# A change to a kernel

A Trainium2 kernel in Tile for eight cores. Each change is traced through the code before it is run; then its result is given, and at the end why.

## The inputs

From the reference program:

~~~python
kernel_name = 'mk_seq_preln_d2_jaxref_r8_e3ba84'
~~~

The reference program's inputs, by name, type and shape, before any split over the cores:

~~~text
L0_attn_x: bfloat16 [16, 512, 128]
L0_attn_Wq: bfloat16 [128, 128]
L0_attn_bq: bfloat16 [128]
L0_attn_Wk: bfloat16 [128, 128]
L0_attn_bk: bfloat16 [128]
L0_attn_Wv: bfloat16 [128, 128]
L0_attn_bv: bfloat16 [128]
L0_attn_Wo: bfloat16 [128, 128]
L0_attn_bo: bfloat16 [128]
L0_attn_m: bfloat16 [16]
L0_ffn_gate_w: bfloat16 [8, 128]
L0_ffn_gate_bias: bfloat16 [8]
L0_ffn_w1: bfloat16 [8, 128, 128]
L0_ffn_w3: bfloat16 [8, 128, 128]
L0_ffn_w2: bfloat16 [8, 128, 128]
L0_ffn_sw1: bfloat16 [256, 128]
L0_ffn_sw3: bfloat16 [256, 128]
L0_ffn_sw2: bfloat16 [128, 256]
L1_attn_Wq: bfloat16 [128, 128]
L1_attn_Wk: bfloat16 [128, 128]
L1_attn_Wv: bfloat16 [128, 128]
L1_attn_Wo: bfloat16 [128, 128]
L1_ffn_norm_weight: bfloat16 [128]
L1_ffn_router_weight: bfloat16 [16, 128]
L1_ffn_router_bias: bfloat16 [16]
L1_ffn_fc1_weight: bfloat16 [16, 512, 128]
L1_ffn_fc1_bias: bfloat16 [16, 512]
L1_ffn_fc2_weight: bfloat16 [16, 128, 512]
L1_ffn_fc2_bias: bfloat16 [16, 128]
~~~

## The kernel

This version passes the check below. Parts that the changes do not touch are left out, as marked.

~~~python
import math
import concourse.bass as bass
import concourse.tile as tile
from concourse import mybir
from concourse.libnrt import PhysicalAddress, get_dma_mask_from_physical, logical_to_physical_core_id
F32 = mybir.dt.float32
BF = mybir.dt.bfloat16
AF = mybir.ActivationFunctionType
ALU = mybir.AluOpType
AX = mybir.AxisListType
GROUPS = [list(range(8))]
NT = 8
C = 32
# ... lines 14 to 17 left out
def kernel(tc, ins, outs):
    nc = tc.nc
    out = outs[0]
    V, S, G, T = nc.vector, nc.scalar, nc.gpsimd, nc.tensor
    import contextlib
    with contextlib.ExitStack() as st:
        cst = st.enter_context(tc.sbuf_pool(name="cst", bufs=1))
        wk = st.enter_context(tc.sbuf_pool(name="wk", bufs=2))
        dram = st.enter_context(tc.tile_pool(name="dram", bufs=1, space=bass.MemoryType.DRAM))
        psA = st.enter_context(tc.psum_pool(name="psA", bufs=2))
        psB = st.enter_context(tc.psum_pool(name="psB", bufs=2))
        psO = st.enter_context(tc.psum_pool(name="psO", bufs=2))
        def po(dt=F32):
            return psO.tile([128, 512] if dt == F32 else [128, 1024], dt, name="po")
        def pa():
            return psA.tile([128, 2, 512], F32, name="pa")
        def pb(dt=F32, shape=None):
            t = psB.tile([128, 512] if dt == F32 else [128, 1024], dt, name="pb")
            return t
# ... lines 37 to 88 left out
        onesf = cst.tile([128, 128], F32, name="onesf")
# ... lines 90 to 103 left out
        def consts2():
# ... lines 105 to 121 left out
            q4 = cst.tile([128, 4], F32, name="q4")
# ... lines 123 to 157 left out
        def tr_psum(srcs, wide=False):
            p = psA.tile([128, 2048], BF, name="pa") if wide else pb(BF)
            for i, s in enumerate(srcs):
                T.transpose(out=p[:, i * 128:(i + 1) * 128], in_=s, identity=ident[:])
            return p[:, 0:len(srcs) * 128].rearrange("p (n f) -> p n f", n=len(srcs))
# ... lines 163 to 182 left out
        f1T = cst.tile([128, 64, 128], BF, name="f1T", tag="f1T")
# ... lines 184 to 191 left out
        def expert_weights(lo, hi, on_act, wide=False):
            for c in range(lo, hi):
                for fn, fT in zip(fns.pop(c), (f1T, f2T)):
                    p = psA.tile([128, 2048], BF, name="pa") if wide == "both" or (wide and fT is f1T) else pb(BF)
                    for i in range(8):
                        T.transpose(out=p[:, i * 128:(i + 1) * 128], in_=fn[:, i, :], identity=ident[:])
                        if i == 3:
                            yield
                    src = p[:, 0:1024].rearrange("p (n f) -> p n f", n=8)
                    if on_act:
                        S.copy(out=fT[:, 8 * c:8 * c + 8, :], in_=src)
                    else:
                        V.tensor_copy(fT[:, 8 * c:8 * c + 8, :], src)
                    if fT is f2T and c + 2 < 8:
                        load_weights(c + 2)
                    yield
# ... lines 208 to 211 left out
        qk = cst.tile([128, NT, 256], BF, name="qk", tag="qk")
# ... lines 213 to 219 left out
        def lin_attn(s):
            sl = slice(4 * s, 4 * s + 4)
# ... lines 222 to 254 left out
            S.copy(out=qT[:, sl, :], in_=tr_psum([qk[:, 4 * s + t, 0:128] for t in range(4)]))
            yield
            p2 = po()
# ... lines 258 to 261 left out
            p3 = po()
            for t in range(4):
                T.matmul(p3[:, t * 128:(t + 1) * 128], lhsT=qT[:, 4 * s + t, :], rhs=mm[:], start=True, stop=True)
            V.tensor_tensor(out=x1[:, sl, :], in0=p3[:].rearrange("p (t d) -> p t d", t=4), in1=x1[:, sl, :], op=ALU.add)
            yield
        s16 = cst.tile([16, 1], F32, name="s16")
        def head_scale():
# ... lines 269 to 271 left out
            V.tensor_scalar(s16[:], s16[:], 1.0, None, ALU.add)
# ... lines 273 to 275 left out
        with tc.manual_schedule(engines=man):
            warm = po()
# ... lines 278 to 283 left out
        triu, trius, iota1, frac, m16p, kvmask, bmb, q4 = consts2()
        lw = l0_weights()
        y1 = cst.tile([128, NT, 128], F32, name="y1", tag="y1")
        y1Tl = cst.tile([128, NT, 128], BF, name="y1Tl", tag="y1Tf")
        y1T = cst.tile([128, NT, 128], BF, name="y1T")
        gB = [cst.tile([128, 8, 4, 128], BF, name="gB%d" % s, tag="gB%d" % s) for s in range(2)]
        gd = dram.tile([2, 8, 4, 128], BF, name="gd")
        x2 = cst.tile([128, NT, 128], F32, name="x2")
# ... lines 292 to 296 left out
        def gate_w():
# ... lines 298 to 300 left out
            gwp = pb(BF)
# ... lines 302 to 304 left out
        def gate_front(s):
            sl = slice(4 * s, 4 * s + 4)
            yield from ln_parts(y1[:, sl, :], x1[:, sl, :], 1.0, 1e-5, True, True)
            if s == 0:
                gps.append(po())
            gp = gps[0]
            p = pb()
            for t in range(4):
                T.transpose(out=p[:, t * 128:(t + 1) * 128], in_=y1[:, 4 * s + t, :], identity=identf[:])
            S.copy(out=y1T[:, sl, :], in_=p[:].rearrange("p (t d) -> p t d", t=4))
            V.tensor_tensor(out=y1Tl[:, sl, :], in0=p[:].rearrange("p (t d) -> p t d", t=4), in1=y1T[:, sl, :], op=ALU.subtract)
# ... lines 316 to 320 left out
        def gate_back():
            gp = gps[0]
            gl = wk.tile([128, NT, 8], F32, name="gl")
            g1 = wk.tile([128, NT], F32, name="g1")
            gpv = gp[:, 0:64].rearrange("p (t e) -> p t e", e=8)
            bc = lambda a: a[:].unsqueeze(2).to_broadcast([128, NT, 8])
            V.tensor_reduce(out=g1[:], in_=gpv, axis=AX.X, op=ALU.max)
# ... lines 328 to 331 left out
            g2 = wk.tile([128, NT], F32, name="g2")
            V.tensor_reduce(out=g2[:], in_=gl[:], axis=AX.X, op=ALU.add)
            V.reciprocal(g2[:], g2[:])
            V.tensor_tensor(out=gl[:], in0=gl[:], in1=bc(g2), op=ALU.mult)
            sb = wk.tile([128, NT, 8], F32, name="sb")
            V.tensor_tensor(out=sb[:], in0=gl[:], in1=gbias[:].unsqueeze(1).to_broadcast([128, NT, 8]), op=ALU.add)
            V.tensor_reduce(out=g1[:], in_=sb[:], axis=AX.X, op=ALU.max)
            eq = wk.tile([128, NT, 8], F32, name="eq")
            V.tensor_tensor(out=eq[:], in0=sb[:], in1=bc(g1), op=ALU.is_ge)
            V.scalar_tensor_tensor(out=eq[:], in0=eq[:], scalar=-1e30, in1=sb[:], op0=ALU.mult, op1=ALU.add)
            V.tensor_reduce(out=g2[:], in_=eq[:], axis=AX.X, op=ALU.max)
            V.tensor_tensor(out=eq[:], in0=sb[:], in1=bc(g2), op=ALU.is_ge)
            for s in range(2):
                V.tensor_tensor(out=gg[:, 0, s, :, :].rearrange("p e t -> p t e"), in0=eq[:, 4 * s:4 * s + 4, :], in1=gl[:, 4 * s:4 * s + 4, :], op=ALU.mult)
            gtp = pb(BF)
# ... lines 347 to 356 left out
        def moe0():
            accs, yvs, hs = [], [], {}
            for s in range(2):
                yvs.append(y1T[:, 4 * s:4 * s + 4, :].rearrange("p t f -> p (t f)"))
            def second(s, e):
                h = hs.pop((s, e))
                for t in range(4):
                    T.matmul(accs[s][:, t * 128:(t + 1) * 128], lhsT=h[:, t * 128:(t + 1) * 128], rhs=w2T[:, e, :], start=(e == 0 and t == 0), stop=(e == 9), skip_group_check=True)
                if e == 9:
                    sl = slice(4 * s, 4 * s + 4)
                    V.tensor_tensor(out=x2[:, sl, :], in0=accs[s][:].rearrange("p (t d) -> p t d", t=4), in1=x1[:, sl, :], op=ALU.add)
# ... lines 368 to 370 left out
            def bcast(n):
                p = pb()
                for t in range(4):
                    T.matmul(p[:, t * 128:(t + 1) * 128], lhsT=ident[:, 4 * (n - 4) + t:4 * (n - 4) + t + 1].to_broadcast([128, 128]), rhs=gT[:], start=True, stop=True)
# ... lines 375 to 386 left out
            def front(n):
                s, e = units[n]
                if 9 <= n < 14 and n % 3 == 0:
                    a, b = pb(), pb()
                else:
                    p = pa()
# ... lines 393 to 402 left out
            def back(n):
                p, sa = sas.pop(n)
                h = wk.tile([128, 512], BF, name="h", bufs=4)
                hs[units[n]] = h
                V.tensor_tensor(out=h[:], in0=p[:], in1=sa[:], op=ALU.mult)
# ... lines 408 to 410 left out
            accs.extend([po(), po()])
            bcast(4)
            back(0)
            front(2)
            bcast(5)
            back(1)
            gated(4)
            front(3)
            second(*units[0])
            back(2)
# ... lines 421 to 423 left out
            second(*units[1])
            back(3)
            yield
            gated(6)
            for n in range(4, 20):
# ... lines 429 to 434 left out
                back(n)
                gated(n + 3)
                second(*units[n - 2])
                yield units[n]
            second(*units[-2])
            second(*units[-1])
            yield (1, 10)
        y2 = cst.tile([128, NT, 128], BF, name="y2", tag="qkv")
# ... lines 443 to 445 left out
        x3 = cst.tile([128, NT, 128], F32, name="x3")
        isc = 1.0 / math.sqrt(8.0)
        kms = {}
        def attn_in(s, gap=0):
            sl = slice(4 * s, 4 * s + 4)
            cp = S.copy if s == 0 else V.tensor_copy
            for _ in ln_parts(y2[:, sl, :], x2[:, sl, :], 1.0, 1e-5):
                yield
                yield from idle(gap)
            cp(out=y2T[:, s, :].rearrange("d (p t) -> d t p", t=4), in_=tr_psum([y2[:, 4 * s + t, :] for t in range(4)]))
            yield
            yield from idle(gap)
            p = pb()
            T.matmul(p[:], lhsT=waT[:, 1, :], rhs=y2T[:, s, :], start=True, stop=True)
            cp(out=k1T[:, s, :], in_=p[:])
            p = pb()
# ... lines 462 to 464 left out
            p = pb()
            for t in range(4):
                T.matmul(p[:, t * 128:(t + 1) * 128], lhsT=y2T[:, s, t * 128:(t + 1) * 128], rhs=waT[:, 2, :], start=True, stop=True)
            cp(out=va[:, sl, :, 0:8], in_=p[:].rearrange("p (t h d) -> p t h d", t=4, d=8))
# ... lines 469 to 476 left out
        def causal(dg, n):
            G.affine_select(out=dg, in_=dg, pattern=([[0, n]] if n > 1 else []) + [[1, 128]], compare_op=ALU.is_ge, fill=0.0, base=0, channel_multiplier=-1)
        def score_unit(s, r, j, km, grp):
            p = pa()
            if j < 4:
# ... lines 482 to 487 left out
                if (s, r, j) == (1, 3, 3):
                    V.tensor_tensor(out=dg, in0=dg, in1=triu[:].unsqueeze(1).to_broadcast([128, 2, 128]), op=ALU.mult)
# ... lines 490 to 492 left out
                grp.append(pt)
            else:
# ... lines 495 to 499 left out
                grp.append(pk)
# ... lines 501 to 511 left out
        def bound(s):
            q2 = []
            for i, src in enumerate((k1T, q1T)):
                q2.append(wk.tile([128, 512], BF, name="q2", tag="xg", bufs=4))
# ... lines 516 to 520 left out
            for i in range(2):
                p = pb()
                T.matmul(p[:], lhsT=bmb[:], rhs=q2[i][:], start=True, stop=True)
                V.tensor_reduce(out=bq[:, 2 * s + i:2 * s + i + 1], in_=p[:], axis=AX.X, op=ALU.max)
# ... lines 525 to 530 left out
        def bound_flag():
            okm = wk.tile([128, 1], BF, name="okm")
            V.tensor_tensor(out=okm[:], in0=okp[:, 0:1], in1=okp[:, 1:2], op=ALU.mult)
            p = pb()
            T.matmul(p[0:1, 0:1], lhsT=okm[:], rhs=ones[:, 0:1], start=True, stop=True)
            V.tensor_scalar(flA[:], p[0:1, 0:1], 127.5, None, ALU.is_lt)
            yield
        o1s = [cst.tile([128, 4, 16, 8], BF, name="o1%d" % s) for s in range(2)]
        def norm(s, oa, lo, hi):
            n = hi - lo
            pvs = []
            for i in range(2):
# ... lines 543 to 545 left out
                pvs.append((pv, rc))
            for i, (pv, rc) in enumerate(pvs):
                V.tensor_tensor(out=o1s[s][:, 2 * i:2 * i + 2, lo:hi, :], in0=pv[:, :, :, 0:8], in1=rc[:, :, 0:n].unsqueeze(3).to_broadcast([128, 2, n, 8]), op=ALU.mult)
        def attn_proj(s, o1, gap=0):
            sl = slice(4 * s, 4 * s + 4)
            o1T = wk.tile([128, 4, 128], BF, name="o1T")
            V.tensor_copy(o1T[:], tr_psum([o1[:, t, :, :].rearrange("p h d -> p (h d)") for t in range(4)]))
            yield
            yield from idle(gap)
            p = pb()
            for t in range(4):
                T.matmul(p[:, t * 128:(t + 1) * 128], lhsT=o1T[:].rearrange("c q f -> c (q f)").rearrange("c (p t) -> c t p", t=4)[:, t, :], rhs=waT[:, 3, :], start=True, stop=True)
            V.tensor_tensor(out=x3[:, sl, :], in0=p[:].rearrange("p (t d) -> p t d", t=4), in1=x2[:, sl, :], op=ALU.add)
            yield
        xn = cst.tile([128, NT, 128], BF, name="xn", tag="y0")
        xnT = cst.tile([128, NT, 128], BF, name="xnT", tag="y0T")
        lg = cst.tile([128, 16, NT], F32, name="lg")
        eg = cst.tile([128, NT, 16], F32, name="eg")
        pos = cst.tile([128, NT, 16], BF, name="pos")
        XE = cst.tile([128, 16, 4, C], BF, name="XE")
        OH = cst.tile([128, NT, 4, C, 4], BF, name="OH", tag="gB0")
# ... lines 567 to 571 left out
        rowmask = cst.tile([128, 1], F32, name="rowmask")
        steps = cst.tile([128, ROUNDS + 1], F32, name="steps")
        def router_consts():
            bp = pb(BF)
# ... lines 576 to 585 left out
            rp = pb(BF)
# ... lines 587 to 593 left out
            V.tensor_reduce(out=rss[:], in_=rsq[:], axis=AX.X, op=ALU.add)
            yield
            rpp = pb()
# ... lines 597 to 599 left out
            V.tensor_reduce(out=rmx[:], in_=rpp[0:1, 0:16], axis=AX.X, op=ALU.max)
            yield
            V.tensor_scalar(rmx[:], rmx[:], 128.0 * 1.05, 1e-30, ALU.mult, ALU.add)
            rr = cst.tile([1, 1], F32, name="rr")
            G.tensor_tensor(out=rr[:], in0=rmx[:], in1=chalf[0:1, :], op=ALU.pow)
            yield
            rbp = pb()
            T.matmul(rbp[:, 0:1], lhsT=onesf[0:1, :], rhs=rr[:], start=True, stop=True)
            yield
            V.tensor_copy(steps[:, 0:1], rbp[:, 0:1])
            for r in range(1, ROUNDS + 1):
                V.tensor_scalar(steps[:, r:r + 1], steps[:, 0:1], 2.0 * float(K + 1) ** -r, None, ALU.mult)
# ... lines 612 to 618 stand in the diff
                V.tensor_scalar(fws[:, r - 1, :], frac[:], steps[:, r + 1:r + 2], None, ALU.mult)
            V.tensor_tensor(out=fws[:, 0, :], in0=fws[:, 0, :], in1=steps[:, 0:1].to_broadcast([128, K + 1]), op=ALU.add)
            V.tensor_scalar(cand0[:], frac[:], steps[:, 1:2], steps[:, 0:1], ALU.mult, ALU.add)
            V.tensor_reduce(out=hm[:], in_=identf[0:32, 0:32].rearrange("p (h e) -> p h e", h=2), axis=AX.X, op=ALU.add)
            V.tensor_tensor(out=sel16[:], in0=identf[0:32, 0:16], in1=identf[0:32, 16:32], op=ALU.add)
            V.tensor_reduce(out=rowmask[:], in_=identf[:].rearrange("p (b r) -> p b r", b=4)[:, :, 31], axis=AX.X, op=ALU.add)
            yield
        def route(s, gap=0):
            sl = slice(4 * s, 4 * s + 4)
            lnp = ln_parts(xn[:, sl, :], x3[:, sl, :], 1.0 + 1e-5, 1e-10, True, lag=True)
            next(lnp)
            yield
            yield from idle(gap)
            next(lnp)
# ... lines 633 to 637 left out
        def route_logits(s):
            if s:
                p = pb(BF)
# ... lines 641 to 645 left out
            else:
                V.tensor_copy(xnT[:, 0:4, :], tr_psum([xn[:, t, :] for t in range(4)]))
            yield
            sl = slice(4 * s, 4 * s + 4)
            p = pb()
# ... lines 651 to 653 left out
            (S.copy if s else V.tensor_copy)(out=lg[:, :, sl], in_=p[:, 0:64].rearrange("p (t e) -> p e t", t=4))
            if s:
                yield
        def softmax_weights(s):
            sl = slice(4 * s, 4 * s + 4)
            lb = wk.tile([128, 4, 16], F32, name="lb")
            V.tensor_tensor(out=lb[:], in0=lg[:, :, sl].rearrange("p e t -> p t e"), in1=rbias[:].unsqueeze(1).to_broadcast([128, 4, 16]), op=ALU.add)
# ... lines 661 to 663 left out
            V.tensor_reduce(out=lm[:], in_=lb[:], axis=AX.X, op=ALU.max)
            if s:
                yield
            V.tensor_tensor(out=lb[:], in0=lb[:], in1=lm[:].unsqueeze(2).to_broadcast([128, 4, 16]), op=ALU.subtract)
            yield
            if s:
                for t in range(4):
                    G.tensor_tensor(out=eg[:, 4 + t, :], in0=ebase[:].to_broadcast([128, 16]), in1=lb[:, t, :], op=ALU.pow)
                    yield
            else:
                S.activation(eg[:, sl, :], lb[:], AF.Exp)
        def slots(s, gap=0):
            sl = slice(4 * s, 4 * s + 4)
            lt = po() if s else pb()
# ... lines 678 to 699 left out
            V.tensor_scalar(st_[:], lt, m8[:, C - 1:C], None, ALU.is_ge)
            V.tensor_tensor(out=m8x[:, s, :, :], in0=m8.unsqueeze(1).to_broadcast([32, 2, C]), in1=hm[:].unsqueeze(2).to_broadcast([32, 2, C]), op=ALU.mult)
# ... lines 702 to 704 left out
            p = (po if s else pb)(BF)
# ... lines 706 to 710 left out
            p = po() if s else pb()
# ... lines 712 to 714 left out
            pv_ = pos[:, sl, :].rearrange("p (h i) e -> p i h e", i=2)
            for i in range(2):
                V.scalar_tensor_tensor(out=pv_[:, i, :, :], in0=p[:, 32 * i:32 * i + 32].rearrange("p (h e) -> p h e", h=2), scalar=1.0,
                                       in1=sl_[:, i, :].rearrange("p (h e) -> p h e", h=2), op0=ALU.add, op1=ALU.mult)
            yield
        def one_hot_rows(s):
            sl = slice(4 * s, 4 * s + 4)
            for t in range(4 * s, 4 * s + 4):
                V.tensor_tensor(out=OH[:, t, :, :, :], in0=pos[:, t, :].rearrange("p (g j) -> p g j", j=4).unsqueeze(2).to_broadcast([128, 4, C, 4]),
                                in1=iota1[:].unsqueeze(1).to_broadcast([128, 4, C, 4]), op=ALU.is_equal)
                yield
            V.scalar_tensor_tensor(out=pos[:, sl, :], in0=pos[:, sl, :], scalar=float(C), in1=pos[:, sl, :], op0=ALU.is_le, op1=ALU.mult)
        def oh(t, g):
            return OH[:, t, g, :, :].rearrange("p c j -> p (c j)")
        def gathers(s):
            for q in (2 * s, 2 * s + 1):
                p = pa()[:, 0, :]
# ... lines 732 to 735 left out
        OHT = cst.tile([128, NT, 4, 128], BF, name="OHT", tag="gB1")
        def one_hots(s):
            for t in range(4 * s, 4 * s + 4):
                S.copy(out=OHT[:, t, :, :], in_=tr_psum([oh(t, g) for g in range(4)]))
                yield
        def one_hots2(t):
            p = tr_psum([oh(t + i, g) for i in range(2) for g in range(4)], True)
            S.copy(out=OHT[:, t:t + 2, :, :].rearrange("p t g f -> p (t g) f"), in_=p)
# ... lines 744 to 746 left out
        def wa_weights():
            S.copy(out=waT[:], in_=tr_psum([wan[:, i, :] for i in range(4)]))
# ... lines 749 to 752 left out
        with tc.manual_schedule(engines=man):
            rcg = router_consts()
            ew = chain(expert_weights(0, 1, True, True), expert_weights(1, 2, True))
            def steps_(*gs):
                for g in gs:
                    next(g, None)
                    yield
            weave(chain(lin_attn(0), gate_front(0)), chain(lin_attn(1), gate_front(1)), chain(residual(), late_consts()), chain(idle(2), lw, gate_w(), wa_weights()), chain(idle(8), steps_(ew, ew)),
                  chain(idle(5), steps_(rcg), idle(1), steps_(rcg, rcg, rcg, rcg)))
            gb = gate_back()
            next(gb)
            next(rcg, None)
            m = moe0()
            for _ in range(2):
                next(ew)
            next(m)
            next(rcg, None)
            for _ in range(2):
                next(ew)
            weave(gb)
            next(rcg, None)
            next(m)
            weave(rcg, ew)
            fill = expert_weights(2, 7, False)
            side, bd = attn_in(0), bound(0)
            for s, e in m:
                if s == 1 and e in (4, 6, 7, 8):
                    next(side)
                if (s, e) == (1, 8):
                    next(bd)
# ... lines 783 to 789 left out
        with tc.manual_schedule(engines=man2):
# ... lines 791 to 794 left out
            def do_pv():
                s, r, j = queue.pop(0)[1]
                if r == 0 and j == 0:
                    oas[s] = [po(), po()]
# ... lines 799 to 807 left out
            for n, (s, r, j) in enumerate(units):
# ... lines 809 to 816 left out
                if j < 4:
                    queue.append((n + (5 if (s, r) == (1, 0) and j == 0 else 2 if r == 3 else 3), (s, r, j)))
# ... lines 819 to 823 left out
                next(side, None)
                if n >= 15:
                    next(fill, None)
            while queue:
                do_pv()
                next(side, None)
# ... lines 830 to 832 left out
            S.preload_act_table(AF.Gelu)
            next(g0)
            next(pr)
            next(g0)
            next(pr)
        def safe_attention(s):
            o1 = o1s[s]
            with tc.For_i(0, 16, 1) as h:
                hd = bass.ds(h, 1)
                km = wk.tile([128, 512], BF, name="km1", tag="sa", bufs=3)
                V.tensor_scalar(km[:], k1T[:, s, :], m16p[:, hd], None, ALU.mult)
                for qt in range(4):
                    n = (qt + 1) * 128
                    p = pa()
# ... lines 847 to 849 left out
                    G.affine_select(out=sc[:, n - 128:n], in_=sc[:, n - 128:n], pattern=[[-1, 128]], compare_op=ALU.is_ge, fill=-1e30, base=0, channel_multiplier=1)
                    nm = wk.tile([128, 1], F32, name="nm")
                    V.tensor_reduce(out=nm[:], in_=sc[:, 0:n], axis=AX.X, op=ALU.max)
                    V.tensor_scalar(nm[:], nm[:], -1.0, None, ALU.mult)
                    pq = wk.tile([128, 512], BF, name="pq", tag="xg", bufs=4)
                    S.activation(pq[:, 0:n], sc[:, 0:n], AF.Exp, bias=nm[:, 0:1])
                    pt = wk.tile([128, 512], BF, name="pt", tag="h", bufs=4)
                    V.tensor_copy(pt[:, 0:n].rearrange("p (k f) -> p k f", f=128), tr_psum([pq[:, k * 128:(k + 1) * 128] for k in range(qt + 1)]))
                    p2 = pb()[:, 0:9]
                    for kt in range(qt + 1):
                        T.matmul(p2, lhsT=pt[:, kt * 128:(kt + 1) * 128], rhs=va[:, 4 * s + kt, hd, :].rearrange("p h d -> p (h d)"), start=(kt == 0), stop=(kt == qt))
                    rc = wk.tile([128, 1], F32, name="rc1")
                    V.reciprocal(rc[:], p2[:, 8:9])
                    V.tensor_scalar(o1[:, qt, hd, :].rearrange("p h d -> p (h d)"), p2[:, 0:8], rc[:, 0:1], None, ALU.mult)
# ... lines 864 to 873 left out
        def fc1(s, g):
            p = f1p[(s, g)] = pa()
            for i in range(2):
                e0 = 4 * g + 2 * i
                T.matmul(p[:, i, :].rearrange("p (a s) -> p a s", a=8), lhsT=b1n[:], rhs=ident[:, 4 * e0:4 * e0 + 8].unsqueeze(2).to_broadcast([128, 8, 64]), start=True, stop=False, skip_group_check=True)
                for k in range(8):
                    T.matmul(p[:, i, k * 64:(k + 1) * 64], lhsT=f1T[:, 4 * e0 + k, :], rhs=XE[:, e0 + k // 4, 2 * s:2 * s + 2, :].rearrange("p q s -> p (q s)"), start=False, stop=True, skip_group_check=True)
                yield
        def gelu(s, g):
            hh = hhs[(s, g)] = wk.tile([128, 4, 4, 64], BF, name="hh", tag="PT", bufs=9)
            S.activation(hh[:].rearrange("p e f s -> p (e f s)"), f1p.pop((s, g))[:].rearrange("p a b -> p (a b)"), AF.Gelu)
        def second(s, g):
            hh = hhs.pop((s, g))
            p = pb()
            T.matmul(p[:, 0:256], lhsT=b2n[:], rhs=esel[:, 4 * g:4 * g + 4, 0:64], start=True, stop=False, skip_group_check=True)
            for e in range(4):
                for f in range(4):
                    T.matmul(p[:, e * 64:(e + 1) * 64], lhsT=f2T[:, 16 * g + 4 * e + f, :], rhs=hh[:, e, f, :], start=False, stop=(f == 3), skip_group_check=True)
            yq = yqs[(s, g)] = wk.tile([128, 2, C, 4], BF, name="yq", bufs=4)
            S.copy(out=yq[:], in_=p[:, 0:256].rearrange("p (e q s) -> p q s e", e=4, q=2))
        def back(s, g, cp=None):
            yq = yqs.pop((s, g))
# ... lines 896 to 905 stand in the diff
            V.tensor_copy(lsb[:], p[:, 0:16])
        def exchange(dst, src, **pattern):
            with tc.collective(replica_groups=GROUPS, shared_outs=[dst], sems=1) as cc:
                (recv,) = cc.sems
                inc = cc.remote_dma_broadcast_einops(dst, src, remote_sem=recv, **pattern)
                cc.wait_inc(recv, inc, acquire=[dst])
        def search():
            cand = cand0[:].unsqueeze(1).to_broadcast([128, 2, K + 1])
            base = fws[:, 0, :].unsqueeze(1).to_broadcast([128, 2, K + 1])
            def compare(e, cand):
                ge = wk.tile([128, K, 8], BF, name="ge", tag="f2k")
                V.tensor_tensor(out=ge[:], in0=DL[:, :, e].unsqueeze(1).to_broadcast([128, K, 8]), in1=cand[:, e, 1:K + 1].unsqueeze(2).to_broadcast([128, K, 8]), op=ALU.is_ge)
# ... lines 918 to 920 left out
            om = wk.tile([128, 1], F32, name="om")
            ov = wk.tile([128, 8, 2], F32, name="ov")
            for r in range(ROUNDS):
                new = wk.tile([128, 2, K + 1], F32, name="cand")
                for e in range(2):
                    pc = po()
# ... lines 927 to 930 left out
                    V.tensor_scalar(ok[:], pc[:, 0:K], 512.0, 0.0, ALU.is_ge, ALU.add, accum_out=nk[:])
                    if e == 0 and 0 < r < ROUNDS - 1:
                        bt = wk.tile([128, 2, K + 1], F32, name="base")
                        V.tensor_tensor(out=bt[:], in0=fws[:, r, :].unsqueeze(1).to_broadcast([128, 2, K + 1]), in1=cand[:, :, 0:1].to_broadcast([128, 2, K + 1]), op=ALU.add)
                        base = bt[:]
                    if r == ROUNDS - 1:
                        V.scalar_tensor_tensor(out=thr[:, e:e + 1], in0=nk[:], scalar=steps[:, r + 1:r + 2], in1=cand[:, e, 0:1], op0=ALU.mult, op1=ALU.add)
                        yield
                        continue
                    if (r, e) == (2, 1):
                        V.tensor_reduce(out=om[:], in_=ov[:].rearrange("p r e -> p (r e)"), axis=AX.X, op=ALU.max)
                    V.scalar_tensor_tensor(out=new[:, e, :], in0=nk[:].to_broadcast([128, K + 1]), scalar=steps[:, r + 1:r + 2], in1=base[:, e, :], op0=ALU.mult, op1=ALU.add)
# ... lines 943 to 949 stand in the diff
        sel = cst.tile([128, NT, 16], F32, name="sel")
        gf = cst.tile([128, NT, 16], F32, name="gf")
        gn = cst.tile([128, NT, 16], BF, name="gn")
        gsl = cst.tile([128, 16], F32, name="gsl")
        def gates():
# ... lines 955 to 961 stand in the diff
                V.tensor_reduce(out=gs[:, sl], in_=gf[:, sl, :], axis=AX.X, op=ALU.add)
            for sl in sls:
                V.tensor_scalar(gs[:, sl], gs[:, sl], 1e-37, None, ALU.max)
            for sl in sls:
# ... lines 966 to 990 stand in the diff
        def scaled(q, act, groups=range(4)):
            for g in groups:
                sc = gsl[:, 4 * q + g:4 * q + g + 1]
                if g in act:
                    S.activation(yts[:, g, q, :], yt[:, g, q, :], AF.Copy, scale=sc)
# ... lines 996 to 1023 stand in the diff
            gelu(0, 1)
            next(lnp)
            rl, B, sw = route_logits(1), slots(1), softmax_weights(1)
            go(ew, ew)
            second(0, 0)
            go(rl)
# ... lines 1030 to 1069 stand in the diff
            widths = wk.tile([128, 9], F32, name="widths", bufs=1)
            for r in range(9):
                V.memset(widths[:, r:r + 1], -1.0 if r == 0 else 2.0 * 8.0 ** -r)
            mx = wk.tile([128, 3], F32, name="mx", bufs=1)
            flat = Dall[:].rearrange("p r f -> p (r f)")
            V.tensor_reduce(out=mx[:, 0:1], in_=flat, axis=AX.X, op=ALU.max)
            V.tensor_reduce(out=mx[:, 1:2], in_=flat, axis=AX.X, op=ALU.min)
            V.tensor_scalar(mx[:, 1:2], mx[:, 1:2], -1.0, None, ALU.mult)
            V.tensor_tensor(out=mx[:, 2:3], in0=mx[:, 0:1], in1=mx[:, 1:2], op=ALU.max)
            p = pb()
            T.transpose(out=p[0:1, 0:128], in_=mx[:, 2:3], identity=identf[:])
            rr = wk.tile([1, 1], F32, name="rr", bufs=1)
            V.tensor_reduce(out=rr[:], in_=p[0:1, 0:128], axis=AX.X, op=ALU.max)
            p = pb()
            T.matmul(p[:, 0:1], lhsT=onesf[0:1, :], rhs=rr[:], start=True, stop=True)
# ... lines 1085 to 1087 left out
            th = wk.tile([128, 2], F32, name="th", bufs=1)
            with tc.For_i(0, 8, 1) as j:
                V.tensor_copy(Dc[:].rearrange("p e (r t) -> p e r t", t=8), Dall[:, :, bass.ds(j * 16, 16)].rearrange("p r (e t) -> p e r t", e=2))
                V.tensor_copy(th[:], steps[:, 0:1].to_broadcast([128, 2]))
                with tc.For_i(1, 9, 1) as r:
                    cd = wk.tile([128, 2, 7], F32, name="cd", bufs=1)
                    V.scalar_tensor_tensor(out=cd[:], in0=frac[:, 1:8].unsqueeze(1).to_broadcast([128, 2, 7]), scalar=steps[:, bass.ds(r, 1)], in1=th[:].unsqueeze(2).to_broadcast([128, 2, 7]), op0=ALU.mult, op1=ALU.add)
                    ge = wk.tile([128, 2, 7, 64], BF, name="ge", tag="f2k")
                    V.tensor_tensor(out=ge[:], in0=Dc[:].unsqueeze(2).to_broadcast([128, 2, 7, 64]), in1=cd[:].unsqueeze(3).to_broadcast([128, 2, 7, 64]), op=ALU.is_ge)
                    pc = pb()
                    for i in range(8):
                        T.matmul(pc[:, 0:112], lhsT=ones[:], rhs=ge[:].rearrange("p e k (a b) -> p (e k) a b", a=8)[:, :, i, :], start=(i == 0), stop=(i == 7))
                    cnt = wk.tile([128, 14], F32, name="cnt", bufs=1)
                    V.tensor_reduce(out=cnt[:], in_=pc[:, 0:112].rearrange("p (k b) -> p k b", b=8), axis=AX.X, op=ALU.add)
                    ok = wk.tile([128, 2, 7], F32, name="ok7", bufs=1)
                    nk = wk.tile([128, 2], F32, name="nk7", bufs=1)
# ... lines 1104 to 1110 stand in the diff
            gates()
            bp = pb(BF)
            T.transpose(out=bp[:, 0:64], in_=b1n[0:64, :], identity=ident[0:64, 0:64])
# ... lines 1114 to 1130 stand in the diff
                        for f in range(4):
# ... lines 1132 to 1158 stand in the diff
            output(3, scatter(3))
        pid = nc.partition_id()
        outv = out[:, :, :].rearrange("(r b) (p h t) d -> b h p r (t d)", b=2, h=2, t=2)
        fin = cst.tile([128, 4, 8, 256], BF, name="fin", tag="f1T")
        with tc.collective(replica_groups=GROUPS, shared_outs=[fin[:]], sems=4) as cc:
            for arm in tc.SwitchCoreId([mybir.EngineType.Pool], n=512):
                rank = arm.logical % 8
                dst = logical_to_physical_core_id(arm.logical - rank, arm.node_id_4, trn_type="TRN2")
                to = PhysicalAddress.from_phys(dst)
                reach = get_dma_mask_from_physical(arm.pa.phys, dst)
                lanes = [e for e in range(16) if reach >> e & 1][-8:]
                mask = sum(1 << e for e in lanes)
                for q in range(4):
                    cc.remote_dma(fin[:, q, rank, :], ob[:, 2 * q:2 * q + 2, :].rearrange("p t d -> p (t d)"),
# ... lines 1173 to 1179 left out
~~~

## The check

Each version is built for the chip and then run in the instruction-level simulator with its race detector on. The run must end, and the outputs must be finite and agree with the reference within bounds. A version can fail by a data race, a semaphore race, a deadlock, NaN or inf, wrong values, a read of memory that it has not written, or a refusal by the build. The simulator fills memory that was never written with NaN and refuses most reads of bytes that still belong to an earlier tile. Tile gives a tile its slot at its first write; tiles of one tag take their slots in the order in which the code first writes them, while other ready work may be reordered; a deadlock over slots is found when the kernel is built.

## Change 1, to the kernel above

~~~diff
--- before.py
+++ after.py
@@ -612,7 +612,7 @@
             V.tensor_scalar(steps[:, 0:1], steps[:, 0:1], -1.0, None, ALU.mult)
             yield
         cand0 = cst.tile([128, K + 1], F32, name="cand0")
-        thr = cst.tile([128, 2], F32, name="thr")
+        thr = cst.tile([128, 3], F32, name="thr")
         fws = cst.tile([128, ROUNDS - 1, K + 1], F32, name="fws")
         def list_consts():
             for r in range(1, ROUNDS):
@@ -896,10 +896,7 @@
             (cp or S.copy)(out=yt[:, g, 2 * s:2 * s + 2, :], in_=tr_psum([yq[:, q, :, :].rearrange("p s e -> p (s e)") for q in range(2)]))
         lsb = cst.tile([128, 16], F32, name="lsb")
         DL = cst.tile([128, 8, 2], F32, name="DL")
-        tha = cst.tile([128, 8, 2], F32, name="tha")
-        thm = tha[:].rearrange("p r e -> p (r e)")
-        fls = cst.tile([128, 1], F32, name="fls")
-        fla = cst.tile([128, 8, 1], F32, name="fla")
+        tha = cst.tile([128, 8, 3], F32, name="tha")
         def lists():
             p = pb()
             T.matmul(p[:, 0:16], lhsT=m8x[:].rearrange("k s h r -> k (s h r)"), rhs=sel16[:], start=True, stop=True)
@@ -943,7 +940,7 @@
                     if (r, e) == (2, 0):
                         V.tensor_tensor(out=ov[:], in0=DL[:], in1=cand[:, :, 0].unsqueeze(1).to_broadcast([128, 8, 2]), op=ALU.is_ge)
                     if (r, e) == (2, 1):
-                        V.tensor_tensor(out=fls[:], in0=om[:], in1=rowmask[:], op=ALU.mult)
+                        V.tensor_tensor(out=thr[:, 2:3], in0=om[:], in1=rowmask[:], op=ALU.mult)
                     ges[e] = compare(e, new)
                     yield
                 cand = new[:]
@@ -955,7 +952,7 @@
             gs = wk.tile([128, NT], F32, name="gs")
             sls = [slice(4 * s, 4 * s + 4) for s in range(2)]
             for sl in sls:
-                V.tensor_tensor(out=sel[:, sl, :], in0=lg[:, :, sl].rearrange("p e t -> p t e"), in1=thm.unsqueeze(1).to_broadcast([128, 4, 16]), op=ALU.is_ge)
+                V.tensor_tensor(out=sel[:, sl, :].rearrange("p t (r e) -> p t r e", e=2), in0=lg[:, :, sl].rearrange("p (r e) t -> p t r e", e=2), in1=tha[:, :, 0:2].unsqueeze(1).to_broadcast([128, 4, 8, 2]), op=ALU.is_ge)
             for sl in sls:
                 V.tensor_tensor(out=gf[:, sl, :], in0=eg[:, sl, :], in1=sel[:, sl, :], op=ALU.mult)
             for sl in sls:
@@ -966,25 +963,19 @@
                 V.reciprocal(gs[:, sl], gs[:, sl])
             for sl in sls:
                 V.tensor_tensor(out=gn[:, sl, :], in0=gf[:, sl, :], in1=gs[:, sl].unsqueeze(2).to_broadcast([128, 4, 16]), op=ALU.mult)
-        def slot_gates():
-            pgs, gms = [], []
-            for s in range(2):
-                pg = pa()[:, 0, :]
-                for q in range(2):
-                    for g in range(4):
-                        for i in range(2):
-                            t = 4 * s + 2 * q + i
-                            T.matmul(pg[:, 16 * q + 4 * g:16 * q + 4 * g + 4], lhsT=oh(t, g), rhs=gn[:, t, 4 * g:4 * g + 4], start=(i == 0), stop=(i == 1))
-                pgs.append(pg)
-            for s in range(2):
-                gm = wk.tile([128, 8, 4], F32, name="gm")
-                V.tensor_tensor(out=gm[:], in0=pgs[s][:, 0:32].rearrange("p (a j) -> p a j", j=4), in1=q4[:].unsqueeze(1).to_broadcast([128, 8, 4]), op=ALU.mult)
-                gms.append(gm)
-            for s in range(2):
-                V.tensor_reduce(out=gsl[:, 8 * s:8 * s + 8], in_=gms[s][:], axis=AX.X, op=ALU.add)
+        def slot_gates(s):
+            pg = pa()[:, 0, :]
+            for q in range(2):
+                for g in range(4):
+                    for i in range(2):
+                        t = 4 * s + 2 * q + i
+                        T.matmul(pg[:, 16 * q + 4 * g:16 * q + 4 * g + 4], lhsT=oh(t, g), rhs=gn[:, t, 4 * g:4 * g + 4], start=(i == 0), stop=(i == 1))
+            gm = wk.tile([128, 8, 4], F32, name="gm")
+            V.tensor_tensor(out=gm[:], in0=pg[:, 0:32].rearrange("p (a j) -> p a j", j=4), in1=q4[:].unsqueeze(1).to_broadcast([128, 8, 4]), op=ALU.mult)
+            V.tensor_reduce(out=gsl[:, 8 * s:8 * s + 8], in_=gm[:], axis=AX.X, op=ALU.add)
         def back_scaled(s, g):
             yq = yqs.pop((s, g))
-            p = tr_psum([yq[:, q, :, :].rearrange("p s e -> p (s e)") for q in range(2)])
+            p = tr_psum([yq[:, q, :, :].rearrange("p s e -> p (s e)") for q in range(2)], True)
             q0 = 2 * s
             S.activation(yts[:, g, q0, :], p[:, 0, :], AF.Copy, scale=gsl[:, 4 * q0 + g:4 * q0 + g + 1])
             V.tensor_scalar(yts[:, g, q0 + 1, :], p[:, 1, :], gsl[:, 4 * q0 + 4 + g:4 * q0 + 5 + g], None, ALU.mult)
@@ -996,28 +987,34 @@
                 else:
                     V.tensor_scalar(yts[:, g, q, :], yt[:, g, q, :], sc, None, ALU.mult)
         def scatter(q):
-            acc = (pb() if q % 2 else po())[:, 0:256]
+            acc = po()[:, 0:256]
             for g in range(4):
                 for i in range(2):
                     T.matmul(acc[:, i * 128:(i + 1) * 128], lhsT=OHT[:, 2 * q + i, g, :], rhs=yts[:, g, q, :], start=(g == 0 and i == 0), stop=(g == 3), skip_group_check=True)
             return acc
+        okB = cst.tile([128, 1], F32, name="okB")
         flB = cst.tile([1, 1], mybir.dt.int32, name="flB")
         def leftover_flag():
             los = wk.tile([128, 1], F32, name="los")
-            V.tensor_reduce(out=los[:], in_=fla[:, :, 0], axis=AX.X, op=ALU.max)
+            V.tensor_reduce(out=los[:], in_=tha[:, :, 2], axis=AX.X, op=ALU.max)
+            yield
             p = po()
-            T.matmul(p[0:1, 0:1], lhsT=los[:], rhs=onesf[:, 0:1], start=True, stop=True)
+            T.matmul(p[:, 0:1], lhsT=onesf[:], rhs=los[:], start=True, stop=True)
             V.tensor_scalar(flB[:], p[0:1, 0:1], 0.5, None, ALU.is_ge)
+            V.tensor_scalar(okB[:], p[:, 0:1], 0.5, None, ALU.is_lt)
         def go(*gens):
             for g in gens:
                 next(g, None)
+        ob = cst.tile([128, NT, 128], BF, name="ob", tag="qk")
+        def output(q, acc):
+            V.scalar_tensor_tensor(out=ob[:, 2 * q:2 * q + 2, :], in0=acc.rearrange("p (t d) -> p t d", t=2), scalar=okB[:, 0:1], in1=x3[:, 2 * q:2 * q + 2, :], op0=ALU.mult, op1=ALU.add)
         with tc.manual_schedule(engines=man):
             g1 = gathers(1)
             oh0, oh1, h1 = one_hots(0), one_hots(1), one_hot_rows(1)
             F = {k: fc1(*k) for k in [(s, g) for s in range(2) for g in range(4)]}
             lnp = ln_parts(xn[:, 4:8, :], x3[:, 4:8, :], 1.0 + 1e-5, 1e-10, pool=True)
             next(lnp)
-            ew = expert_weights(7, 8, True, "both")
+            ew = expert_weights(7, 8, True, True)
             go(F[0, 0], F[0, 0])
             gelu(0, 0)
             go(F[0, 1], F[0, 1])
@@ -1030,40 +1027,51 @@
             go(F[0, 2], B, rl, F[0, 2])
             gelu(0, 2)
             second(0, 1)
-            go(F[0, 3], F[0, 3])
+            go(ew, ew, F[0, 3], F[0, 3])
             gelu(0, 3)
             second(0, 2)
-            back(0, 0)
-            back(0, 1)
             go(B, sw, B, sw, B, sw, sw, B, B, B, B)
             go(B)
             lists()
             exchange(DL[:], lsb[:], rearrange="R p (S c) -> S p R c")
-            go(oh0, B, ew, ew, oh0)
+            go(B)
+            back(0, 0)
+            back(0, 1)
+            second(0, 3)
             go(sw, sw, sw)
             go(h1, h1, g1, h1, h1, g1)
             S_ = search()
             go(S_, h1)
             back(0, 2)
-            go(S_, S_, F[1, 0], S_, F[1, 0])
+            go(S_, S_)
+            back(0, 3)
+            go(oh0, F[1, 0], S_, F[1, 0])
             gelu(1, 0)
+            go(S_, oh0, oh0, S_, F[1, 1], oh0, S_, F[1, 1])
+            gelu(1, 1)
             go(S_)
-            second(0, 3)
-            go(S_, F[1, 1], oh0, S_, F[1, 1])
-            gelu(1, 1)
-            back(0, 3)
-            go(S_)
-            exchange(fla[:], fls[:], repeat="R p e -> S p R e")
-            go(F[1, 2], oh0, S_, F[1, 2])
+            go(F[1, 2], oh1, S_, F[1, 2])
             gelu(1, 2)
+            go(oh1)
             weave(S_)
             exchange(tha[:], thr[:], repeat="R p e -> S p R e")
             second(1, 0)
-            leftover_flag()
-            go(oh1)
             go(F[1, 3], F[1, 3])
             gelu(1, 3)
-            go(oh1, oh1)
+            gates()
+            lf = leftover_flag()
+            next(lf)
+            second(1, 1)
+            slot_gates(0)
+            scaled(0, ())
+            slot_gates(1)
+            next(lf, None)
+            second(1, 2)
+            one_hots2(6)
+            a0 = scatter(0)
+            scaled(1, (3,))
+            output(0, a0)
+            second(1, 3)
         Dall = cst.tile([128, 8, 128], F32, name="Dall", tag="qkv")
         exchange(Dall[:], lg[:].rearrange("p e t -> p (e t)"), repeat="R p f -> S p R f")
         def full_thresholds():
@@ -1104,7 +1112,7 @@
                     for e in range(2):
                         V.tensor_scalar(ok[:, e, :], cnt[:, 7 * e:7 * e + 7], 512.0, 0.0, ALU.is_ge, ALU.add, accum_out=nk[:, e:e + 1])
                     V.scalar_tensor_tensor(out=th[:], in0=nk[:], scalar=steps[:, bass.ds(r, 1)], in1=th[:], op0=ALU.mult, op1=ALU.add)
-                V.tensor_copy(tha[:, bass.ds(j, 1), :].rearrange("p j e -> p (j e)"), th[:])
+                V.tensor_copy(tha[:, bass.ds(j, 1), 0:2].rearrange("p j e -> p (j e)"), th[:])
         rvB = nc.values_load(flB[0:1, 0:1], min_val=0, max_val=1)
         with tc.If(rvB != 0):
             full_thresholds()
@@ -1114,17 +1122,17 @@
             b1T = wk.tile([128, 64], F32, name="b1T", bufs=1)
             V.tensor_copy(b1T[:], bp[:, 0:64])
             lw_ = wk.tile([128, NT, 16], F32, name="lw_", bufs=1)
-            V.scalar_tensor_tensor(out=lw_[:], in0=pos[:], scalar=0.5, in1=gn[:], op0=ALU.is_lt, op1=ALU.mult)
+            V.tensor_copy(lw_[:], gn[:])
             xw = wk.tile([128, 1024], BF, name="PT", bufs=9)
             V.tensor_scalar(xw[:], xnT[:].rearrange("p t f -> p (t f)"), nwT[:, 0:1], None, ALU.mult)
             with tc.For_i(0, 16, 1) as e:
                 with tc.For_i(0, 2, 1) as hf:
                     hd = [wk.tile([128, 1024], BF, name="PT", bufs=9) for _ in range(2)]
                     for fp in range(2):
-                        p = pa()
                         for i in range(2):
-                            T.matmul(p[:, i, :], lhsT=f1T[:, bass.ds(4 * e + 2 * fp + i, 1), :].rearrange("p a f -> p (a f)"), rhs=xw[:, bass.ds(hf * 512, 512)], start=True, stop=True)
-                            S.activation(hd[fp][:, i * 512:(i + 1) * 512], p[:, i, :], AF.Gelu, bias=b1T[:, bass.ds(4 * e + 2 * fp + i, 1)])
+                            p = po()
+                            T.matmul(p[:], lhsT=f1T[:, bass.ds(4 * e + 2 * fp + i, 1), :].rearrange("p a f -> p (a f)"), rhs=xw[:, bass.ds(hf * 512, 512)], start=True, stop=True)
+                            S.activation(hd[fp][:, i * 512:(i + 1) * 512], p[:], AF.Gelu, bias=b1T[:, bass.ds(4 * e + 2 * fp + i, 1)])
                     for t in range(4):
                         p = pb()
                         T.matmul(p[:, 0:128], lhsT=esel[:, bass.ds(e, 1), :].rearrange("p a f -> p (a f)"), rhs=b2n[:], start=True, stop=False)
@@ -1132,27 +1140,13 @@
                             c0 = (f % 2) * 512 + t * 128
                             T.matmul(p[:, 0:128], lhsT=hd[f // 2][:, c0:c0 + 128], rhs=f2T[:, bass.ds(4 * e + f, 1), :].rearrange("p a f -> p (a f)"), start=False, stop=(f == 3))
                         V.scalar_tensor_tensor(out=x3[:, bass.ds(4 * hf + t, 1), :].rearrange("p a f -> p (a f)"), in0=p[:, 0:128], scalar=lw_[:, bass.ds(4 * hf + t, 1), bass.ds(e, 1)].rearrange("p a e -> p (a e)"), in1=x3[:, bass.ds(4 * hf + t, 1), :].rearrange("p a f -> p (a f)"), op0=ALU.mult, op1=ALU.add)
-        ob = cst.tile([128, NT, 128], BF, name="ob", tag="qk")
-        def output(q, acc):
-            V.tensor_tensor(out=ob[:, 2 * q:2 * q + 2, :], in0=acc.rearrange("p (t d) -> p t d", t=2), in1=x3[:, 2 * q:2 * q + 2, :], op=ALU.add)
+            V.tensor_copy(ob[:, 0:2, :], x3[:, 0:2, :])
         with tc.manual_schedule(engines=man):
-            gates()
-            second(1, 1)
-            go(oh1)
-            back(1, 0)
-            slot_gates()
-            second(1, 2)
-            scaled(0, ())
-            a0 = scatter(0)
-            scaled(1, (2, 3))
-            output(0, a0)
             a1 = scatter(1)
+            output(1, a1)
+            back_scaled(1, 0)
             back_scaled(1, 1)
-            second(1, 3)
-            output(1, a1)
             back_scaled(1, 2)
-            scaled(2, (), (0,))
-            scaled(3, (0,), (0,))
             back_scaled(1, 3)
             a2 = scatter(2)
             output(2, a2)
~~~

### Trace

1. Hunks, in the diff's order.
- `thr` grows from 2 to 3 columns.
- `tha` becomes `[128, 8, 3]`; `thm`, `fls` and `fla` go.
- The round-2 flag is written to `thr[:, 2:3]`.
- `gates` compares through four-dim views with `tha[:, :, 0:2]`.
- `slot_gates` takes `s`; `back_scaled` transposes in tag `pa`.
- `scatter` always uses `po`; `okB` is new; `leftover_flag` becomes a generator; `ob` and `output` move up and `output` multiplies by `okB`.
- `expert_weights(7, 8)` takes `True`; the schedule is reordered; gating, `scatter(0)` and `output(0)` move ahead of the `If`; the `fla` exchange goes.
- Fallback: thresholds go to `0:2`, `lw_` copies `gn`, fc1 uses `po`, `ob[:, 0:2]` is recopied.
- The tail keeps scatters 1 to 3 and now has four `back_scaled`.

2. Are all three columns of `thr` written before `exchange(tha[:], thr[:], ...)`? Column 2 is written at `(r, e) == (2, 1)`, below the `continue` of the last round, as `fls` was. Columns 0 and 1 come from `thr[:, e:e + 1]` in the last round. `weave(S_)` drains the generator just before the exchange. Each rank sends 3 floats per partition, and 8 ranks fill `[8, 3]`, matching `R p e -> S p R e`. No earlier reader of `tha` is printed, so a fast peer overwrites nothing live, and `acquire=[dst]` orders the local readers.

3. Do the `gates` operands agree? Out `sel` with `p t (r e) -> p t r e` is `[128, 4, 8, 2]`. In0 `lg[:, :, sl]` with `p (r e) t -> p t r e` is the same shape, with column 2r+e. In1 is `tha[:, :, 0:2].unsqueeze(1)` broadcast to it, entry (r, e). The old flattened `thm` used the same 2r+e numbering. Three free dims are a legal count for this `tensor_tensor`, since the Trainium skill, on DVE scalar operands, describes its layout as three 3-D patterns. All operands are in SBUF. Every printed use of `thm` was in `gates` and is rewritten.

4. Does the flag survive as a generator? The first `next(lf)` writes `los` from `tha[:, :, 2]`. The second runs matmul `lhsT=onesf[:]`, `[128, 128]`, with `rhs=los[:]`, `[128, 1]`, so every output partition holds the sum of `los`. `flB` tests >= 0.5 and `okB` tests < 0.5, which are exact complements. Both are written before `output(0, a0)` and before `values_load`. `next(lf, None)` absorbs the StopIteration.

5. Generator counts.
- `ew`: one chunk, two tensors, two yields each, so 4; two pairs of `next` reach the last copy. `second(0, 3)`, which reads f2T 48 to 63, follows the second pair. `F[0, 3]` reads f1T 56 to 63, written in the first pair.
- `B`: 1+7+1+1 as before, and the last still precedes `h1`.
- `oh0`: one in `go(oh0, F[1, 0], ...)`, then three, so 4 and OHT 0 to 3.
- `oh1`: two, so OHT 4 and 5. `one_hots2(6)` fills 6 and 7.
- `h1`: five, so OH 4 to 7 and the rewrite of `pos`.
All of OHT is written before its scatter.

6. Does `one_hots2(6)` fit PSUM? Eight 128-column BF blocks take 2048 bytes in a `[128, 2048]` BF tile, exactly its first bank. Each transpose has unit step and even count. The destination `p (t g) f` has 8 blocks, matching. The new wide tile in `back_scaled` holds 256 columns, 512 bytes of one bank. There S and V read the same bank; the bank-level tracking of a tile serializes the two engines.

7. Can slots deadlock? All three PSUM tags have 2 bufs.
- `pa`: an open `F` holds one. `F[1, 0]` is open over one `S_`, `F[1, 1]` over `oh0` (`pb`) and `S_` (`po`). Each `gelu` frees it before `slot_gates(0)`, whose reader is V right after. Then come `slot_gates(1)` and `one_hots2`, each read at once.
- `pb`: the f2T half of `ew` now takes it and copies out inside the same `go`. `second` and `back` each read theirs at once.
- `po`: the printed part of `search` reads `pc` before its yield. `leftover_flag`'s tile is read by V before `scatter(0)` takes another, and `output(0, a0)` follows. The tail reads each `acc` before the next scatter.
No printed tile waits for a release that is traced later.

8. `yq` has 4 bufs. (0,0) to (0,2) are made, two are popped, (0,3) is made, and then `back(0, 2)` and `back(0, 3)` run. After that (1,0) to (1,3) fill exactly four and are held across the `If` until the tail; the fallback makes no `yq`. `hh` on tag `PT` is fully consumed by `second(1, 3)` before the fallback takes `PT`.

9. `yt` and `yts`. `scaled(0, ())` and `scaled(1, (3,))` read `yt` groups 0 to 3 at q 0 and 1, written by `back(0, 0..3)`. They read `gsl` 0 to 7, written by `slot_gates(0)`. `scatter(2)` and `scatter(3)` read `yts` q 2 and 3, all from `back_scaled(1, 0..3)`, with `gsl` 8 to 15 from `slot_gates(1)`. `yt[:, :, 2:4]` is neither written nor read now.

10. `slot_gates` accumulation: a `start` matmul clears the written bits of its bank. Groups run strictly i=0 then i=1 before the next start, so no open group loses its bits.

11. Does the taken fallback stay right? `okB` is 0, so the slot result vanishes. Dropping the `pos < 0.5` mask makes `lw_` carry every gate, which replaces it. `x3` is updated after `output(0)`, and `ob[:, 0:2]` is recopied; q 1 to 3 read the updated `x3` in the tail. When not taken, `okB` is 1 and the formula is the old add.

12. `output` operands: `acc` is the only PSUM tensor, `okB[:, 0:1]` a per-partition SBUF pointer, and `x3` is in SBUF. This is legal, because the PSUM page of the Trainium skill allows one PSUM tensor input and does not count pointer scalars. The fallback's fc1 in `po` is 512 fp32, one bank.

13. `ob` shares tag `qk` and now takes its slot before the fallback. A tile of that tag first written inside the fallback would wait on `ob` until the end. The only printed sharer is `qk`, read long before in `lin_attn`. `Dall` is on `qkv`, another tag. The definition of `Dc` is left out, so nothing is concluded from it.

14. Removing the `fla` exchange takes its `cc.wait_inc` and its semaphore together, as both lie inside `exchange`. No increment is left without a wait. Space shrinks by two small tiles and grows by `okB` and `tha`, which is negligible.

15. Weighing: no printed line gives a fault. The riskiest new access is `output(0, a0)` ahead of the `If`, since `x3` may still change. It is closed by `V.tensor_copy(ob[:, 0:2, :], x3[:, 0:2, :])` and by `okB`. What remains is a hidden sharer of tag `qk`, which would be a deadlock. The forecast is a pass.

Verdict before the run: it passes the check (chance of passing: 82 in 100).

### Result

The version passed the check.

## Why change 1 passed

A near version deadlocked:

~~~text
concourse.bass_interp.DeadlockException: Deadlock detected!
Tile fin_3313 (needed by I-3314, InstRemoteDMABroadcastHostgenTriggerAnt from kernel.py::1157) is waiting for a slot of tag 'f1T' of pool 'cst' (bufs=1); all of that tag's slots are held by f1T_181.
Tile pa_3057 (needed by I-2937, BassTileConditionalBlock from kernel.py::1100) is waiting for a slot of tag 'pa' (without tag= or offset=, a tile's tag is its name) of pool 'psA' (bufs=2); only 1 of that tag's slots is held (by pa_2898), but this control-flow block can't start until as many are free as its body uses.
If the tiles on a line above must be live at the same time, raise bufs= for their tag or give some of them another tag.
[cut]
~~~

From that version to this one (the hunks that bear on the fault; 9 others are left out):

~~~diff
--- before.py
+++ after.py
@@ -1040,20 +1044,33 @@
             go(S_, h1)
             back(0, 2)
-            go(S_, S_, F[1, 0], S_, F[1, 0])
+            go(S_, S_)
+            back(0, 3)
+            go(oh0, F[1, 0], S_, F[1, 0])
             gelu(1, 0)
+            go(S_, oh0, oh0, S_, F[1, 1], oh0, S_, F[1, 1])
+            gelu(1, 1)
             go(S_)
-            second(0, 3)
-            go(S_, F[1, 1], oh0, S_, F[1, 1])
-            gelu(1, 1)
-            back(0, 3)
-            go(S_)
-            exchange(fla[:], fls[:], repeat="R p e -> S p R e")
-            go(F[1, 2], oh0, S_, F[1, 2])
+            go(F[1, 2], oh1, S_, F[1, 2])
             gelu(1, 2)
+            go(oh1)
             weave(S_)
             exchange(tha[:], thr[:], repeat="R p e -> S p R e")
-            leftover_flag()
             second(1, 0)
             go(F[1, 3], F[1, 3])
+            gelu(1, 3)
+            gates()
+            lf = leftover_flag()
+            next(lf)
+            second(1, 1)
+            slot_gates(0)
+            scaled(0, ())
+            slot_gates(1)
+            next(lf, None)
+            second(1, 2)
+            one_hots2(6)
+            a0 = scatter(0)
+            scaled(1, (3,))
+            output(0, a0)
+            second(1, 3)
         Dall = cst.tile([128, 8, 128], F32, name="Dall", tag="qkv")
         exchange(Dall[:], lg[:].rearrange("p e t -> p (e t)"), repeat="R p f -> S p R f")
@@ -1113,8 +1130,8 @@
                     hd = [wk.tile([128, 1024], BF, name="PT", bufs=9) for _ in range(2)]
                     for fp in range(2):
-                        p = pa()
                         for i in range(2):
-                            T.matmul(p[:, i, :], lhsT=f1T[:, bass.ds(4 * e + 2 * fp + i, 1), :].rearrange("p a f -> p (a f)"), rhs=xw[:, bass.ds(hf * 512, 512)], start=True, stop=True)
-                            S.activation(hd[fp][:, i * 512:(i + 1) * 512], p[:, i, :], AF.Gelu, bias=b1T[:, bass.ds(4 * e + 2 * fp + i, 1)])
+                            p = po()
+                            T.matmul(p[:], lhsT=f1T[:, bass.ds(4 * e + 2 * fp + i, 1), :].rearrange("p a f -> p (a f)"), rhs=xw[:, bass.ds(hf * 512, 512)], start=True, stop=True)
+                            S.activation(hd[fp][:, i * 512:(i + 1) * 512], p[:], AF.Gelu, bias=b1T[:, bass.ds(4 * e + 2 * fp + i, 1)])
                     for t in range(4):
                         p = pb()
@@ -1124,26 +1141,9 @@
                             T.matmul(p[:, 0:128], lhsT=hd[f // 2][:, c0:c0 + 128], rhs=f2T[:, bass.ds(4 * e + f, 1), :].rearrange("p a f -> p (a f)"), start=False, stop=(f == 3))
                         V.scalar_tensor_tensor(out=x3[:, bass.ds(4 * hf + t, 1), :].rearrange("p a f -> p (a f)"), in0=p[:, 0:128], scalar=lw_[:, bass.ds(4 * hf + t, 1), bass.ds(e, 1)].rearrange("p a e -> p (a e)"), in1=x3[:, bass.ds(4 * hf + t, 1), :].rearrange("p a f -> p (a f)"), op0=ALU.mult, op1=ALU.add)
-        ob = cst.tile([128, NT, 128], BF, name="ob", tag="qk")
-        def output(q, acc):
-            V.tensor_tensor(out=ob[:, 2 * q:2 * q + 2, :], in0=acc.rearrange("p (t d) -> p t d", t=2), in1=x3[:, 2 * q:2 * q + 2, :], op=ALU.add)
+            V.tensor_copy(ob[:, 0:2, :], x3[:, 0:2, :])
         with tc.manual_schedule(engines=man):
-            gates()
-            slot_gates(0)
-            gelu(1, 3)
-            second(1, 1)
-            scaled(0, ())
-            go(oh1)
-            slot_gates(1)
-            a0 = scatter(0)
-            scaled(1, (2, 3))
-            output(0, a0)
-            second(1, 2)
-            go(oh1)
             a1 = scatter(1)
-            second(1, 3)
             output(1, a1)
-            go(oh1)
             back_scaled(1, 0)
-            go(oh1)
             back_scaled(1, 1)
             back_scaled(1, 2)
~~~

The riskiest place is PSUM at `with tc.If(rvB != 0):`. The rule comes from the message: a control-flow block "can't start until as many are free as its body uses".

In the near version `go(F[1, 3], F[1, 3])` filled a `pa` tile before the If, while its only reader, `gelu(1, 3)`, stood after it, behind `slot_gates(0)`. The fallback took its fc1 tiles with `p = pa()`. The message has one of two slots held, by `pa_2898`, likely that tile, and the block waiting, so the body must need two. The reader that would free the slot comes after the block. The `fin_3313` line likely follows: `fin` needs the slot of `f1T`, which the fallback still reads.

Here `gelu(1, 3)` follows `go(F[1, 3], F[1, 3])` before the If. The `pa` tiles of `slot_gates(0)`, `slot_gates(1)` and `one_hots2(6)` are also read there. The body now takes `po` instead, and `output(0, a0)` empties `a0` before the If, so both `po` slots can come free. Either of the two edits alone looks sufficient for `pa`; not run. In the earlier passing kernel the body also used `pa()`, and the early `gelu(1, 3)` protected it.

On a chip. No chip run of this version is shown, and a pass in the simulator leaves that open.

The trace in hindsight. The forecast was right. Step 7 decided it: "Each `gelu` frees it before `slot_gates(0)`" and the `po` reads ahead of the If leave the slots free, though the step never counted what the block's body itself needs at its start.

Step 5 is false in "`F[0, 3]` reads f1T 56 to 63": with `e0` 12 and 14, `4 * e0 + k` runs 48 to 63; only 56 to 63 come from chunk 7.

Step 13's doubt about a hidden sharer of tag `qk`, and the definition of `Dc`, rested on left-out lines; the pass settles that the build found no such cycle. Step 7 also leaned on the printed part of `search`.

To carry over. When work moves across a Tile `If`, count for each PSUM tag the tiles written before it but read only after it, and compare what is left with the slots that the body uses.
